# A change to a kernel

A Trainium2 kernel in raw Bass. Each change is traced through the code before it is run; then its result is given, and at the end why.

## The inputs

From the reference program:

~~~python
kernel_name = 'mk_seq_postln_d2_jaxref_r8_61a16f'
~~~

The reference program's inputs, by name, type and shape:

~~~text
L0_attn_hidden_states: float32 [4, 1024, 128]
L0_attn_Wq: float32 [128, 128]
L0_attn_Wk: float32 [128, 128]
L0_attn_Wv: float32 [128, 128]
L0_attn_conv_q: float32 [128, 4]
L0_attn_conv_k: float32 [128, 4]
L0_attn_conv_v: float32 [128, 4]
L0_attn_Wb: float32 [4, 128]
L0_attn_Wmix: float32 [4, 128]
L0_attn_norm_w: float32 [32]
L0_attn_Wo: float32 [128, 128]
L0_ffn_router_w: float32 [8, 128]
L0_ffn_w1: float32 [8, 256, 128]
L0_ffn_w2: float32 [8, 128, 256]
L1_attn_a_param: float32 [128]
L1_attn_w_in: float32 [8, 16, 16]
L1_attn_w_a: float32 [8, 16, 16]
L1_ffn_w1_w: float32 [512, 128]
L1_ffn_w1_s: float32 [512]
L1_ffn_w2_w: float32 [512, 128]
L1_ffn_w2_s: float32 [512]
L1_ffn_h1_w: float32 [512, 512]
L1_ffn_h1_s: float32 [512]
L1_ffn_h2_w: float32 [512, 512]
L1_ffn_h2_s: float32 [512]
L1_ffn_w3_w: float32 [128, 512]
L1_ffn_w3_s: float32 [128]
~~~

## The kernel

This version passes the check below. Parts that the changes do not touch are left out, as marked.

~~~python
from contextlib import ExitStack
import numpy as np
import concourse.bass as bass
import concourse.mybir as mybir
from concourse.alu_op_type import AluOpType as ALU
F32 = mybir.dt.float32
F32R = mybir.dt.float32r
U32 = mybir.dt.uint32
ACT = mybir.ActivationFunctionType
AX = mybir.AxisListType
B, L, D = 4, 1024, 128
NH, DK, C = 4, 32, 32
TOK = 128
NT = L // TOK
W = B * TOK
CN = TOK // C
CT = B * CN
NC = NT * CT
TAPS = 4
HALO = TAPS - 1
E, HID = 8, 256
HC = HID // 128
FF = 512
FC = FF // 128
LN_EPS, RMS_EPS, L2_EPS = 1e-5, 1e-5, 1e-6
WF = 2 * FF + 2 * FC * FF + FC * 128
WM = 2 * E * HID
WCH = WF // NT
SK, SQ, SV, SATT, SKT, SVT = range(6)
NPACK = 6
C_ID, C_MEAN, C_HEAD, C_CAUSAL, C_EYE, C_SEL = 0, 128, 256, 384, 416, 448
N_CONST = C_SEL + E
V_S1, V_S2, V_HS1, V_HS2, V_S3, V_NORM, V_AP = 0, 4, 8, 12, 16, 17, 18
V_EPS, V_L2E, N_VEC = 19, 20, 21
def build(nc, io):
    ctx = ExitStack()
    with ctx:
# ... lines 38 to 45 left out
        def sb(name, shape, dt=F32):
            at = top[0]
            top[0] += cols(shape)
            return over(name, shape, dt, at)
# ... lines 50 to 54 left out
        vec = sb("vec", [128, N_VEC])
# ... lines 56 to 72 left out
        x3 = sb("x3", [128, W]); x3h = sb("x3h", [128, W], F32R); x3l = sb("x3l", [128, W], F32R)
        acc = sb("acc", [128, W])
        gb = sb("gb", [128, 2, W]); yg = sb("yg", [128, 2, W]); hf = sb("hf", [128, 2, W])
        a1, a2, a3, a4, a5, oT = (sb(n, [128, W]) for n in ("a1", "a2", "a3", "a4", "a5", "oT"))
        temps = top[0]
        m1, m2, m3, m4 = (sb(n, [128, W]) for n in ("m1", "m2", "m3", "m4"))
        f1, f2, f3 = (sb(n, [128, W]) for n in ("f1", "f2", "f3"))
        pk = sb("pk", [128, CT, NPACK, C])
        xt = sb("xt", [128, B, TOK + HALO])
# ... lines 82 to 88 stand in the diff
        ws = sb("ws", [128, WCH])
        at_fa = top[0]
        fah = sb("fah", [128, FC, W], F32R); fal = sb("fal", [128, FC, W], F32R)
        at_fb = top[0]
        fbh = sb("fbh", [128, FC, W], F32R); fbl = sb("fbl", [128, FC, W], F32R)
        at_wm = top[0]
        wmh = sb("wmh", [128, WM], F32R); wml = sb("wml", [128, WM], F32R)
        wfh = sb("wfh", [128, WF], F32R); wfl = sb("wfl", [128, WF], F32R)
# ... lines 97 to 110 left out
        bank = [ps(f"bank{i}") for i in range(8)]
        t1, t2, t3, t4, t5 = a1, a2, a3, a4, a5
        O_G, O_U, O_H1, O_H2, O_W3 = 0, FF, 2 * FF, 2 * FF + FC * FF, 2 * FF + 2 * FC * FF
# ... lines 114 to 126 left out
        S = {n: sem(n) for n in names}
# ... lines 128 to 135 left out
        def after(name, n):
            return S[name], n + (1 if name in START else 0)
        block = ctx.enter_context(nc.Block())
        V, A, P, G = nc.vector, nc.scalar, nc.tensor, nc.gpsimd
        def rep(ap, axis, n):
            shape = list(ap.shape)
            shape[axis] = n
            return ap.broadcast_to(shape)
        def heads(n):
            return rep(cst[:, C_HEAD:C_HEAD + 128].rearrange("p (o h c) -> p o h c", o=1, h=NH), 1, n)
        def f32(ap):
# ... lines 147 to 169 stand in the diff
                sp.dma_start(xt[:, :, :], io["xh"][:, bass.ds(t * B, B), :]).then_inc(S["x_in"], 16)
            def load_tile(t):
                sp.wait_ge(*after("y1", t))
                load_x(t)
                sp.wait_ge(*after("o_ready", t))
                sp.dma_start(pk[:, :, 1:, :], io["pack"][:, bass.ds(t * CT, CT), :, :]).then_inc(S["pk_loaded"], 16)
                sp.dma_start(tb[:, :, :, :].rearrange("p b n c -> p (b n) c"),
                             io["tt"][:, bass.ds(t * CT, CT), :]).then_inc(S["tb_in"], 16)
            def store_out(t):
                sp.wait_ge(*after("x4", t + 1))
                sp.dma_start(io["out"][:, bass.ds(t * W, W)], f1[:, :]).then_inc(S["out_stored"], 16)
# ... lines 181 to 183 left out
            sp.dma_start(vec[:, :], io["vec"]).then_inc(S["w_in"], 16)
# ... lines 185 to 188 left out
            with sp.Fori(0, NT) as t:
# ... lines 190 to 193 left out
                sp.dma_start(xt[:, :, :], io["xh"][:, bass.ds((t + 1) * B, B), :]).then_inc(S["x_in"], 16)
                sp.wait_ge(*after("gram_read", 2 * t + 2))
                sp.dma_start(io["pack"][:, bass.ds(t * CT, CT), :, :], pk[:, :, 1:, :]).then_inc(S["pk_stored"], 16)
            sp.wait_ge(*after("qkv_proj", 3 * NT))
            sp.dma_start(stg[:, :], io["wm"]).then_inc(S["wm_in"], 16)
            sp.wait_ge(S["tt_read"], 8)
# ... lines 200 to 211 stand in the diff
        @block.tensor
        def _(pe):
            def mm(out, lhsT, rhs, start=True, stop=True, skip=False):
                return P.matmul(out, lhsT, rhs, start=start, stop=stop, skip_group_check=skip)
            def mm3(out, wh, wl, xh, xl, start=True, stop=True):
                mm(out, wh, xl, start=start, stop=False)
                mm(out, wl, xh, start=False, stop=False)
                return mm(out, wh, xh, start=False, stop=stop)
            def flat(ap):
                return ap.rearrange("p h c -> p (h c)")
            def project(t):
                pe.wait_ge(S["x_in"], 16 * t + 16)
                pe.wait_ge(*after("bt_ready", t))
                mm(by_seq(bank[3][:, :]), wsm[:, 0, :], xv).then_inc(S["beta_proj"], 1)
# ... lines 226 to 275 left out
            pe.wait_ge(*after("ws_lo", NT))
            def mean_product(n, t, src, bk):
                pe.wait_ge(*after("y" + n, t + 1))
                mm(bank[bk][:, :], mean_w, src[:, :]).then_inc(S["mu" + n], 1)
            def var_product(n, t, src, bk):
                pe.wait_ge(S["sq" + n], t + 1)
                mm(bank[bk][:, :], mean_w, src[:, :]).then_inc(S["var" + n], 1)
            def delta_wu(t, n):
                pe.wait_ge(S["texp_ready"], CN * t + n + 1)
# ... lines 285 to 291 stand in the diff
                k = CN * t + n
                pe.wait_ge(*after("wu_ready", k + 1))
                pe.wait_ge(*after("qp_step", 2 * k))
                for b in range(B):
                    i = mm(bank[1][:, b * 64:(b + 1) * 64], flat(spread[:, 2 * b, :, :]),
                           flat(pk[:, b * CN + n, SATT:SKT + 1, :]))
                i.then_inc(S["m4_done"], 1)
                pe.wait_ge(*after("o_copied", k))
                for b in range(B):
                    mm(bank[2][:, b * 64:(b + 1) * 64], flat(spread[:, 2 * b + 1, :, :]),
                       flat(pk[:, b * CN + n, SATT:SKT + 1, :]), start=b == 0, stop=False, skip=True)
            def delta_state(t, n):
                k = CN * t + n
                pe.wait_ge(*after("qp_step", 2 * k + 2))
                pe.wait_ge(*after("s_ready", k))
                for b in range(B):
                    i = mm(bank[2][:, b * 64:(b + 1) * 64], flat(sexp[:, b, :, :]),
                           flat(qpc[:, b, :, :]), start=False, stop=b == B - 1, skip=True)
# ... lines 310 to 317 stand in the diff
            def gate_rows(t, e):
                pe.wait_ge(*after("gt_ready", t + 1))
                pe.wait_ge(*after("gb_ready", E * t + e))
                mm(bank[7][:, :], sel[0:40, e:e + 1].broadcast_to([40, 128]), gtT[0:40, :]).then_inc(S["gbp_done"], 1)
            def down(t, e):
                pe.wait_ge(*after("lo0", E * t + e + 1))
                pe.wait_ge(*after("yg_ready", E * t + e))
                for c in range(HC):
# ... lines 326 to 368 stand in the diff
                g, u = O_G + c * 128, O_U + c * 128
                mm3(bank[o][:, :], wfh[:, g:g + 128], wfl[:, g:g + 128], x3h[:, :], x3l[:, :]).then_inc(S["g_done"], 1)
                pe.wait_ge(*after("glu_f", FC * f + max(c - 1, 0)))
                mm3(bank[o + 1][:, :], wfh[:, u:u + 128], wfl[:, u:u + 128], x3h[:, :], x3l[:, :]).then_inc(S["u_done"], 1)
            def hidden(f, o, base, xh, xl, ready, done):
                for c in range(FC):
                    if o == 0:
                        pe.wait_ge(*(after(ready, FC * f + c + 1)))
                    w = base + c * FF + o * 128
# ... lines 378 to 393 stand in the diff
                if a is not None:
                    pe.wait_ge(S["osq_done"], a + 1)
                    pe.wait_ge(*after("o_copied", CN * a + CN))
                    mm(bank[2][:, :], head_w, a2[:, :]).then_inc(S["oss_done"], 1)
                if f is not None:
                    glu(f, 2)
                if m is not None:
                    var_product("2", m, m2, 1)
                if f is not None:
                    glu(f, 3)
                    pe.wait_ge(*after("g_act", FC * f + FC - 1))
                    hidden(f, 0, O_H1, fah, fal, "fa_ready", "h1_done")
# ... lines 406 to 411 stand in the diff
                    mm(bank[0][:, :], wsm[:, 3, :], x2[:, :]).then_inc(S["lru_proj"], 1)
                    mm(bank[1][:, :], wsm[:, 4, :], x2[:, :]).then_inc(S["lru_proj"], 1)
                if f is not None:
                    hidden(f, 1, O_H1, fah, fal, "fa_ready", "h1_done")
# ... lines 416 to 436 left out
                if f is not None:
                    hidden(f, 1, O_H2, fbh, fbl, "fb_ready", "h2_done")
                    hidden(f, 2, O_H2, fbh, fbl, "fb_ready", "h2_done")
                if a is not None:
                    pe.wait_ge(S["gate_ready"], a + 1)
                    for b in range(B):
                        i = mm(bank[3][0:E, b * TOK:(b + 1) * TOK], gate[:, b, :], ident)
# ... lines 444 to 455 stand in the diff
            schedule(pe, dense, tails)
        @block.scalar
        def _(act):
            eps = vec[:, V_EPS:V_EPS + 1]
            l2e = vec[:, V_L2E:V_L2E + 1]
            act.wait_ge(S["w_in"], 32)
            act.wait_ge(S["sp_step"], 1)
            A.activation(spv[:, 1:2], spv[:, 0:1], ACT.Exp, scale=-1.0).then_inc(S["sp_step"], 1)
            act.wait_ge(S["wtap_f"], 1)
            A.activation(wtaph[:, :, :, :], wtap[:, :, :, :], ACT.Copy).then_inc(S["wtap_hi"], 1)
            with act.Fori(0, NT) as t:
                dst = [t3, t4, t5]
                for m in range(3):
                    act.wait_ge(*after("qkv_proj", 3 * t + m + 1))
                    act.wait_ge(*after("qn_done", t) if m < 2 else after("v_done", t))
                    A.activation(dst[m][:, :], bank[m][:, :], ACT.Silu).then_inc(S["qkv_act"], 1)
# ... lines 472 to 484 left out
                for m in range(2):
                    act.wait_ge(*after("rs_ln", 2 * t + m + 1))
                    A.activation(hf[:, m, :], hf[:, m, :], ACT.Exp, scale=-0.5).then_inc(S["rs_act"], 1)
            for g in range(8):
                act.wait_ge(S["kkt_done"], g + 1)
                A.activation(apm[:, 4 * g:4 * g + 4, :, :].rearrange("p j h i -> p (j h i)"), bank[g % 2][:, :],
                             ACT.Copy).then_inc(S["kkt_read"], 1)
            act.wait_ge(S["wm_in"], 16)
            act.wait_ge(S["tt_done"], 8)
            for g in range(2):
                c = slice(g * WM // 2, (g + 1) * WM // 2)
                A.activation(wmh[:, c], stg[:, c], ACT.Copy).then_inc(S["wm_hi"], 1)
            def square(n, t, src, dst):
                act.wait_ge(*after("d" + n, t + 1) if n in "134" else (S["d" + n], t + 1))
                A.activation(dst[:, :], src[:, :], ACT.Square).then_inc(S["sq" + n], 1)
            def rstd_ln(n, t, bk, dst):
                act.wait_ge(S["var" + n], t + 1)
                A.activation(dst[:, :], bank[bk][:, :], ACT.Ln, bias=eps).then_inc(S["rs" + n], 1)
# ... lines 503 to 541 stand in the diff
                A.activation(gb[:, c % 2, :], bank[4 + 2 * (c % 2)][:, :], ACT.Silu,
                             scale=vec[:, V_S1 + c:V_S1 + c + 1]).then_inc(S["g_act"], 1)
            def gelu(f, o, done, acted, v, free, n):
                act.wait_ge(S[done], FC * f + o + 1 + (1 if done in START else 0))
                act.wait_ge(*after(free, n))
                A.activation(hf[:, o % 2, :], bank[4 + o][:, :], ACT.Gelu, scale=vec[:, v + o:v + o + 1])\
                    .then_inc(S[acted], 1)
            def gelu1(f, o):
                if o < 2:
                    gelu(f, o, "h1_done", "h1_act", V_HS1, "fa_ready", FC * f + 3 + o)
                else:
                    gelu(f, o, "h1_done", "h1_act", V_HS1, "fb_ready", FC * f + o - 1)
            def gelu2(f, o):
                if o < 2:
# ... lines 556 to 563 stand in the diff
                if A_:
                    act.wait_ge(*after("o_ready", a + 1))
                    A.activation(a2[:, :], a1[:, :], ACT.Square).then_inc(S["osq_done"], 1)
                if F_:
                    silu(f, 1)
                if M_:
                    square("2", m, m1, m2)
# ... lines 571 to 584 stand in the diff
                    act.wait_ge(S["x2"], m + 1)
                    act.wait_ge(S["lru_proj"], 2 * m + 1)
# ... lines 587 to 592 stand in the diff
                    A.activation(m3[:, :], m2[:, :], ACT.Exp, scale=spv[:, 10:11], bias=spv[:, 10:11])\
                        .then_inc(S["lru_a"], 1)
                    act.wait_ge(S["lru_m"], m + 1)
# ... lines 596 to 617 stand in the diff
                    gelu2(f, 1)
                if A_:
                    act.wait_ge(S["tk3"], a + 1)
                    A.activation(gw[:, :, 0], gw[:, :, 1], ACT.Tanh, scale=0.5).then_inc(S["th_done"], 1)
                if F_:
# ... lines 623 to 626 left out
        def _(pool):
# ... lines 628 to 631 left out
            G.tensor_tensor(wtap[:, :, :, :], rep(wqkv[:, :, :].rearrange("p m (o n) -> p m o n", o=1), 2, TAPS),
                            conv[:, :, :, :], ALU.mult).then_inc(S["wtap_f"], 1)
# ... lines 634 to 636 left out
            with pool.Fori(0, NT) as t:
# ... lines 638 to 644 left out
                G.tensor_tensor(wfl[:, cs], ws[:, :], f32(wfh[:, cs]), ALU.subtract).then_inc(S["ws_lo"], 1)
            pool.wait_ge(S["kkt_read"], 8)
            pool.wait_ge(S["tinit"], 2)
            for j in range(C - 1):
# ... lines 649 to 654 left out
                G.tensor_tensor(m, a, r, ALU.mult).then_inc(S["tg_mul"], 1)
                pool.wait_ge(S["tg_mul"], j + 1)
                o = tpm[:, 3:4, j + 1:C, 0:k]
                G.tensor_tensor(o, o, m, ALU.subtract).then_inc(S["tg_step"], 1)
            pool.wait_ge(S["wm_hi"], 1)
# ... lines 660 to 678 stand in the diff
                            if e == 1:
                                pool.wait_ge(*after("y2", m))
                            else:
# ... lines 682 to 698 stand in the diff
            tt, ts, stt = V.tensor_tensor, V.tensor_scalar, V.scalar_tensor_tensor
            dve.wait_ge(S["cst_in"], 16)
            V.tensor_copy(sel[0:40, :], cst[0:40, C_SEL:C_SEL + E])
            V.memset(f32(gtT[:, :]), 0.0)
            V.memset(sexp[:, :, :, :], 0.0)
            V.memset(hst[:, :], 0.0).then_inc(S["s_zero"], 1)
# ... lines 705 to 712 left out
            stt(col(0), ap, -1.0, ap, ALU.mult, ALU.max).then_inc(S["sp_step"], 1)
# ... lines 714 to 793 left out
            def centre(n, t, buf, bk):
                dve.wait_ge(S["mu" + n], t + 1)
                tt(buf[:, :], buf[:, :], bank[bk][:, :], ALU.subtract).then_inc(S["d" + n], 1)
            def scale(n, t, buf, rs, out):
                dve.wait_ge(*after("rs" + n, 2 * t + 2) if n in "34" else (S["rs" + n], 2 * t + 2))
                return tt(out[:, :], buf[:, :], rs[:, :], ALU.mult)
            def delta_spread(t, n):
                k = CN * t + n
                dve.wait_ge(*after("m2_done", k + 1))
                dve.wait_ge(*after("os_done", k))
                tt(spread[:, :, :, :], rep(bank[0][:, 0:256].rearrange("p (s o c) -> p s o c", s=8, o=1), 2, NH),
                   heads(8), ALU.mult).then_inc(S["wu_ready"], 1)
            def delta_qp(t, n):
# ... lines 807 to 809 left out
                tt(qpc[:, :, 0, :], pk[:, n:CT:CN, SQ, :], bk[:, :, 0, :], ALU.subtract).then_inc(S["qp_step"], 1)
                tt(qpc[:, :, 1, :], rep(eye.rearrange("p (o c) -> p o c", o=1), 1, B), bk[:, :, 1, :],
                   ALU.subtract).then_inc(S["qp_step"], 1)
            def delta_out(t, n):
# ... lines 814 to 819 left out
                V.tensor_copy(oT[:, :].rearrange("p (b n c) -> p b n c", b=B, n=CN)[:, :, n, :], ob[:, :, 0, :])\
                    .then_inc(S["o_copied"], 1)
            def gated(m, e):
                k = E * m + e
                dve.wait_ge(*after("dn_done", k + 1))
# ... lines 825 to 867 stand in the diff
                    V.tensor_copy(dst[:, o, :], hf[:, o % 2, :]).then_inc(S[done], 1)
                def hi1(o):
                    if F_:
                        hi(o, "h1_act", "h1_hi", fbh, "h2_done", FC * f)
# ... lines 872 to 891 stand in the diff
                    centre("2", m, m1, 0)
                if F_:
                    glu(1)
                    glu(2)
                    glu(3)
                if A_:
                    dve.wait_ge(S["ors_done"], 2 * a + 2)
                    stt(a3[:, :], a1[:, :], vec[:, V_NORM:V_NORM + 1], a5[:, :], ALU.mult, ALU.mult)\
# ... lines 900 to 905 stand in the diff
                    tt(by_seq(a1[:, :]), by_seq(bank[3][:, :]), xv, ALU.add).then_inc(S["y1"], 1)
                if M_:
                    dve.wait_ge(S["lru_t"], 2 * m + 1)
                    stt(m1[:, :], m1[:, :], 1.0, x2[:, :], ALU.add, ALU.mult).then_inc(S["lru_gx"], 1)
                    dve.wait_ge(S["lru_a"], 2 * m + 1)
                    ts(m4[:, :], m4[:, :], 1.0, -1e-19, ALU.subtract, ALU.min).then_inc(S["lru_m"], 1)
                    dve.wait_ge(S["lru_mult"], m + 1)
                    dve.wait_ge(S["lru_gx"], m + 1)
                    stt(m1[:, :], m1[:, :], 0.5, m4[:, :], ALU.mult, ALU.mult).then_inc(S["lru_b"], 1)
# ... lines 915 to 921 left out
                    V.tensor_copy(hst[:, :], m2[:, TOK - 1:W:TOK]).then_inc(S["hst_ready"], 1)
# ... lines 923 to 960 left out
                if A_:
                    dve.wait_ge(S["th_done"], a + 1)
                    ts(gw[:, :, 1], gw[:, :, 0], -0.5, 0.5, ALU.mult, ALU.add).then_inc(S["tk6"], 1)
                    dve.wait_ge(S["tk6"], 2 * a + 1)
                    ts(gw[:, :, 0], gw[:, :, 0], 0.5, 0.5, ALU.mult, ALU.add).then_inc(S["tk6"], 1)
# ... lines 966 to 971 left out
                    tt(gate[:, :, :], gt2[:, :, 0, :], gt2[:, :, 1, :], ALU.add).then_inc(S["gate_ready"], 1)
                hi2(2)
                hi2(3)
                if A_:
                    dve.wait_ge(S["gtp_done"], a + 1)
# ... lines 977 to 995 stand in the diff
    T = lambda m: np.ascontiguousarray(m.T)
    x = f("L0_attn_hidden_states")
    xp = np.pad(x, ((0, 0), (HALO, 0), (0, 0)))
    xh = np.stack([xp[b, t * TOK:t * TOK + TOK + HALO].T for t in list(range(NT)) + [NT - 1] for b in range(B)], axis=1)
# ... lines 1000 to 1002 left out
    rep = lambda m: np.repeat(m, DK, axis=0).T
# ... lines 1004 to 1020 left out
    vec = np.zeros((128, N_VEC), np.float32)
# ... lines 1022 to 1027 left out
    vec[:, V_NORM] = np.tile(f("L0_attn_norm_w"), NH)
# ... lines 1029 to 1039 left out
def program(nc, ins):
    io = {n: nc.dram_tensor(f"in_{n}", v.shape, F32, kind="ExternalInput").ap() for n, v in ins.items()}
    io["out"] = nc.dram_tensor("out_0", (128, NT * W), F32, kind="ExternalOutput").ap()
    io["pack"] = nc.dram_tensor("pack", (128, NC, NPACK - 1, C), F32, kind="Internal").ap()
    io["tt"] = nc.dram_tensor("tt", (128, NC, C), F32, kind="Internal").ap()
# ... lines 1045 to 1054 left out
~~~

## The check

Each version is built for the chip and then run in the instruction-level simulator with its race detector on. The run must end, and the outputs must be finite and agree with the reference within bounds. A version can fail by a data race, a semaphore race, a deadlock, NaN or inf, wrong values, a read of memory that it has not written, or a refusal by the build. The simulator fills memory that was never written with NaN and refuses most reads of bytes that still belong to an earlier tile. The race detector takes semaphore waits and drains, with what follows from them, as order. Queue order serves between TensorE's matmuls and transposes, except in the row-tile case below; on another engine it does not order a compute instruction's write after an earlier compute instruction's read, whatever the distance. It also counts as data races, when nothing orders them, two engines on one PSUM bank and 32-partition quadrant, reads included; two matmuls from different row tiles of one tiling mode into one bank and quadrant; and two Pool instructions in which different Q7 cores both read or both write the same 16 partitions, the cores being counted from each operand's start partition. A wait on an engine's compute instruction covers its earlier compute instructions. Most reads of SBUF or PSUM bytes last written under another tensor's name are refused, padding included.

## Change 1, to the kernel above

~~~diff
--- before.py
+++ after.py
@@ -82,7 +82,7 @@
         xv = xt[:, :, HALO:HALO + TOK]
         xth = sb("xth", [128, B, TOK + HALO], F32R); xtl = sb("xtl", [128, B, TOK + HALO], F32R)
         tb = sb("tb", [128, B, CN, C])
-        texp = sb("texp", [128, B, NH, C])
+        texp = sb("texp", [128, 2, B, NH, C])
         spread = sb("spread", [128, 8, NH, C])
         sexp = sb("sexp", [128, B, NH, DK])
         qpc = sb("qpc", [128, B, 2, C])
@@ -147,23 +147,27 @@
             return ap.bitcast(F32)
         def by_seq(ap):
             return ap.rearrange("p (b n) -> p b n", b=B)
+        LN_EXP = "natural_log_exp_and_others"
         def by_chunk(ap):
             return ap.rearrange("p (c i) -> p c i", c=CT)
         def schedule(eng, dense, tails):
             dense(None, 0, None)
-            tails(None, None, 0)
+            tails(None, None, 0, None)
             dense(0, 1, None)
-            tails(None, 0, 1)
+            tails(None, 0, 1, None)
             dense(1, 2, None)
-            with eng.Fori(1, NT - 2) as t:
-                tails(t - 1, t, t + 1)
+            tails(0, 1, 2, None)
+            dense(2, 3, 0)
+            with eng.Fori(2, NT - 2) as t:
+                tails(t - 1, t, t + 1, t - 2)
                 dense(t + 1, t + 2, t - 1)
-            tails(NT - 3, NT - 2, NT - 1)
+            tails(NT - 3, NT - 2, NT - 1, NT - 4)
             dense(NT - 1, None, NT - 3)
-            tails(NT - 2, NT - 1, None)
+            tails(NT - 2, NT - 1, None, NT - 3)
             dense(None, None, NT - 2)
-            tails(NT - 1, None, None)
+            tails(NT - 1, None, None, NT - 2)
             dense(None, None, NT - 1)
+            tails(None, None, None, NT - 1)
         @block.sync
         def _(sp):
             def load_x(t):
@@ -200,12 +204,13 @@
             sp.dma_start(io["tt"], kkc[:, :, :]).then_inc(S["tt_stored"], 16)
             sp.wait_ge(S["tt_stored"], 16)
             sp.wait_ge(*after("pk_stored", 16 * NT))
-            def dense(m, a, l):
+            def dense(m, a, f):
+                pass
+            def tails(f, m, a, l):
+                if a is not None and (not isinstance(a, int) or a < NT - 1):
+                    load_tile(a + 1)
                 if l is not None:
                     store_out(l)
-            def tails(f, m, a):
-                if a is not None and (not isinstance(a, int) or a < NT - 1):
-                    load_tile(a + 1)
             load_tile(0)
             schedule(sp, dense, tails)
             sp.wait_ge(*after("out_stored", 16 * NT))
@@ -285,7 +290,7 @@
                 pe.wait_ge(S["pk_loaded"], 16 * t + 16)
                 pe.wait_ge(*after("wu_ready", CN * t + n))
                 for b in range(B):
-                    i = mm(bank[0][:, b * 64:(b + 1) * 64], flat(texp[:, b, :, :]),
+                    i = mm(bank[0][:, b * 64:(b + 1) * 64], flat(texp[:, n % 2, b, :, :]),
                            flat(pk[:, b * CN + n, SKT:SVT + 1, :]))
                 i.then_inc(S["m2_done"], 1)
             def delta_attn(t, n):
@@ -310,8 +315,8 @@
                 i.then_inc(S["os_done"], 1)
             def up(t, e):
                 pe.wait_ge(*after("x1", t + 1))
-                pe.wait_ge(*after("gelu_done", 3 * (E * t + e)))
                 for c in range(HC):
+                    pe.wait_ge(*after("gelu_done", 3 * (E * t + e) - 1 + c if e else 3 * E * t))
                     o = O_UP + e * HID + c * 128
                     mm3(bank[4 + c][:, :], wmh[:, o:o + 128], wml[:, o:o + 128], x1h[:, :], x1l[:, :])\
                         .then_inc(S["up_done"], 1)
@@ -326,43 +331,48 @@
                     if c == 1:
                         pe.wait_ge(*after("lo1", E * t + e + 1))
                     o, s = O_DN + (e * HC + c) * 128, (e % 2) * HC + c
-                    i = mm3(bank[6][:, :], wmh[:, o:o + 128], wml[:, o:o + 128], fah[:, s, :], fal[:, s, :],
+                    i = mm3(bank[6][:, :], wmh[:, o:o + 128], wml[:, o:o + 128], fbh[:, s, :], fbl[:, s, :],
                             start=c == 0, stop=c == HC - 1)
                 i.then_inc(S["dn_done"], 1)
-            def dense(m, a, l):
-                if l is not None and m is None:
-                    mean_product("4", l, f1, 3)
-                    var_product("4", l, f2, 3)
+            def dense(m, a, f):
                 if a is not None:
                     pe.wait_ge(*after("lg_ready", a))
                     pe.wait_ge(*after("gt_ready", a))
+                    delta_wu(a, 0)
                 for e in range(E):
                     if m is not None:
+                        up(m, e)
                         if e == 0:
-                            if l is not None:
-                                pe.wait_ge(*after("y4", l + 1))
                             pe.wait_ge(*after("gt_ready", m + 1))
-                        up(m, e)
                         gate_rows(m, e)
-                    if a is not None and e % 2 == 0:
-                        delta_wu(a, e // 2)
-                    if a is not None and e % 2 == 1:
-                        delta_state(a, e // 2)
-                    if l is not None and m is not None and e == 1:
-                        mean_product("4", l, f1, 3)
-                    if l is not None and m is not None and e == 3:
-                        var_product("4", l, f2, 3)
-                    if a is not None and e == 5:
+                    if e == 0 and f is not None:
+                        output_product(f)
+                    if a is not None:
+                        (delta_state if e % 2 else delta_attn)(a, e // 2)
+                    if f is not None and e == 1:
+                        mean_product("4", f, f1, 3)
+                    if a is not None and e == 4:
                         pe.wait_ge(S["x_in"], 16 * (NT + 1) + 16 * a + 16)
-                        if l is not None:
-                            pe.wait_ge(*after("rs4", 2 * l + 1))
+                        if f is not None:
+                            pe.wait_ge(*after("d4", f + 1))
                         mm(by_seq(bank[3][:, :]), wsm[:, 1, :], xv).then_inc(S["mixl_done"], 1)
                     if m is not None and e:
                         down(m, e - 1)
-                    if a is not None and e % 2 == 0:
-                        delta_attn(a, e // 2)
+                    if a is not None and e % 2 and e < E - 1:
+                        delta_wu(a, e // 2 + 1)
+                    if f is not None and e == E - 1:
+                        if a is not None:
+                            pe.wait_ge(*after("mix_act", a + 1))
+                        var_product("4", f, f2, 3)
                 if m is not None:
                     down(m, E - 1)
+            def output_product(f):
+                for c in range(FC):
+                    pe.wait_ge(S["f2_ready"], FC * f + c + 1)
+                    w = O_W3 + c * 128
+                    i = mm3(bank[6][:, :], wfh[:, w:w + 128], wfl[:, w:w + 128], fah[:, c, :], fal[:, c, :],
+                            start=c == 0, stop=c == FC - 1)
+                i.then_inc(S["w3_done"], 1)
             def glu(f, c):
                 o = 4 + 2 * (c % 2)
                 pe.wait_ge(*after("g_act", FC * f + max(c - 1, 0)))
@@ -378,16 +388,16 @@
                     i = mm3(bank[4 + o][:, :], wfh[:, w:w + 128], wfl[:, w:w + 128], xh[:, c, :], xl[:, c, :],
                             start=c == 0, stop=c == FC - 1)
                 i.then_inc(S[done], 1)
-            def tails(f, m, a):
+            def tails(f, m, a, l):
                 if f is not None:
+                    last = f + 2 if m is not None else NT
                     pe.wait_ge(*after("x3_ready", f + 1))
-                    pe.wait_ge(*after("y4", f))
-                    last = f + 2 if f is not m and m is not None else NT
                     pe.wait_ge(*after("gelu_done", 3 * E * last))
                     glu(f, 0)
                 if m is not None:
                     mean_product("2", m, m1, 0)
                 if f is not None:
+                    pe.wait_ge(*after("y4", f))
                     pe.wait_ge(*after("gb_ready", E * last))
                     pe.wait_ge(*after("yg_ready", E * last))
                     glu(f, 1)
@@ -406,6 +416,8 @@
                     pe.wait_ge(*after("g_act", FC * f + FC))
                 if a is not None:
                     pe.wait_ge(S["og_done"], a + 1)
+                    if l is not None:
+                        pe.wait_ge(*after("rs4", 2 * l + 1))
                     mm(bank[3][:, :], wsm[:, 2, :], a3[:, :]).then_inc(S["wo_done"], 1)
                 if m is not None:
                     pe.wait_ge(S["x2"], m + 1)
@@ -444,12 +456,7 @@
                     i.then_inc(S["gtp_done"], 1)
                 if f is not None:
                     hidden(f, 3, O_H2, fbh, fbl, "fb_ready", "h2_done")
-                    for c in range(FC):
-                        pe.wait_ge(S["f2_ready"], FC * f + c + 1)
-                        w = O_W3 + c * 128
-                        i = mm3(bank[4][:, :], wfh[:, w:w + 128], wfl[:, w:w + 128], fah[:, c, :], fal[:, c, :],
-                                start=c == 0, stop=c == FC - 1)
-                    i.then_inc(S["w3_done"], 1)
+                    pe.wait_ge(S["h2_act"], FC * f + FC)
                 if m is not None:
                     pe.wait_ge(*after("d3", m + 1))
                     pe.wait_ge(*after("rs3", 2 * m + 1))
@@ -503,39 +510,32 @@
             def rstd_exp(n, t, dst):
                 act.wait_ge(*after("rs" + n, 2 * t + 1) if n in "34" else (S["rs" + n], 2 * t + 1))
                 A.activation(dst[:, :], dst[:, :], ACT.Exp, scale=-0.5).then_inc(S["rs" + n], 1)
-            def dense(m, a, l):
-                if m is None and l is not None:
-                    square("4", l, f1, f2)
-                    rstd_ln("4", l, 3, f3)
-                    rstd_exp("4", l, f3)
-                if m is None and a is not None:
-                    act.wait_ge(S["mixl_done"], a + 1)
-                    A.activation(a4[:, :], bank[3][:, :], ACT.Tanh, scale=0.5).then_inc(S["mix_act"], 1)
-                if m is None:
-                    return
+            def dense(m, a, f):
                 for e in range(E):
-                    k = E * m + e
-                    s = (e % 2) * HC
-                    act.wait_ge(S["up_done"], HC * k + 1)
-                    act.wait_ge(*after("lo0", k))
-                    A.activation(hf[:, 0, :], bank[4][:, :], ACT.Gelu).then_inc(S["gelu_done"], 1)
-                    act.wait_ge(*after("dn_done", E * m + max(e - 1, 0)))
-                    A.activation(fah[:, s, :], bank[4][:, :], ACT.Gelu).then_inc(S["gelu_done"], 1)
-                    act.wait_ge(S["up_done"], HC * k + 2)
-                    act.wait_ge(*after("lo1", k))
-                    A.activation(hf[:, 1, :], bank[5][:, :], ACT.Gelu).then_inc(S["gelu_done"], 1)
-                    act.wait_ge(S["gbp_done"], k + 1)
-                    act.wait_ge(*after("yg_ready", E * m + max(e - 1, 0)))
-                    A.activation(gb[:, e % 2, :], bank[7][:, :], ACT.Copy).then_inc(S["gb_ready"], 1)
-                    if l is not None and e == 2:
-                        square("4", l, f1, f2)
-                    if l is not None and e == 4:
-                        rstd_ln("4", l, 3, f3)
-                        rstd_exp("4", l, f3)
-                    if a is not None and e == 6:
+                    if m is not None:
+                        k = E * m + e
+                        s = (e % 2) * HC
+                        act.wait_ge(S["up_done"], HC * k + 1)
+                        act.wait_ge(*after("lo0", k))
+                        if e == 0 and f is not None:
+                            act.wait_ge(S["f2_ready"], FC * f + 3)
+                        A.activation(hf[:, 0, :], bank[4][:, :], ACT.Gelu).then_inc(S["gelu_done"], 1)
+                        act.wait_ge(*after("dn_done", E * m + max(e - 1, 0)))
+                        A.activation(fbh[:, s, :], bank[4][:, :], ACT.Gelu).then_inc(S["gelu_done"], 1)
+                        act.wait_ge(S["up_done"], HC * k + 2)
+                        act.wait_ge(*after("lo1", k))
+                        if e == 0 and f is not None:
+                            act.wait_ge(S["f2_ready"], FC * f + 4)
+                        A.activation(hf[:, 1, :], bank[5][:, :], ACT.Gelu).then_inc(S["gelu_done"], 1)
+                        act.wait_ge(S["gbp_done"], k + 1)
+                        act.wait_ge(*after("yg_ready", E * m + max(e - 1, 0)))
+                        A.activation(gb[:, e % 2, :], bank[7][:, :], ACT.Copy).then_inc(S["gb_ready"], 1)
+                    if a is not None and e == 5:
                         act.wait_ge(S["mixl_done"], a + 1)
                         act.wait_ge(*after("x1", a))
                         A.activation(a4[:, :], bank[3][:, :], ACT.Tanh, scale=0.5).then_inc(S["mix_act"], 1)
+                    if f is not None and e == 3:
+                        square("4", f, f1, f2)
             def silu(f, c):
                 act.wait_ge(S["g_done"], FC * f + c + 1)
                 act.wait_ge(*after("glu_f", FC * f + max(c - 1, 0)))
@@ -556,8 +556,8 @@
                     gelu(f, o, "h2_done", "h2_act", V_HS2, "fb_ready", FC * f + 3 + o)
                 else:
                     gelu(f, o, "h2_done", "h2_act", V_HS2, "f2_ready", FC * f + o - 1)
-            def tails(f, m, a):
-                F_, M_, A_ = f is not None, m is not None, a is not None
+            def tails(f, m, a, l):
+                F_, M_, A_, L_ = f is not None, m is not None, a is not None, l is not None
                 if F_:
                     act.wait_ge(*after("yg_ready", E * (f + 2 if M_ else NT)))
                     silu(f, 0)
@@ -571,14 +571,20 @@
                 if F_:
                     silu(f, 2)
                     silu(f, 3)
+                if A_ or M_ or L_:
+                    A.preload_act_table_set(LN_EXP)
                 if A_:
                     act.wait_ge(S["oss_done"], a + 1)
                     A.activation(a5[:, :], bank[2][:, :], ACT.Ln, scale=1.0 / DK, bias=eps).then_inc(S["ors_done"], 1)
                     act.wait_ge(S["ors_done"], 2 * a + 1)
                     A.activation(a5[:, :], a5[:, :], ACT.Exp, scale=-0.5).then_inc(S["ors_done"], 1)
+                if L_:
+                    rstd_ln("4", l, 3, f3)
                 if M_:
                     rstd_ln("2", m, 1, m3)
                     rstd_exp("2", m, m3)
+                if L_:
+                    rstd_exp("4", l, f3)
                 if F_:
                     gelu1(f, 0)
                 if M_:
@@ -587,6 +593,11 @@
                     A.activation(m1[:, :], bank[0][:, :], ACT.Tanh, scale=0.5).then_inc(S["lru_t"], 1)
                     act.wait_ge(S["lru_proj"], 2 * m + 2)
                     A.activation(m2[:, :], bank[1][:, :], ACT.Tanh, scale=0.5).then_inc(S["lru_t"], 1)
+                if F_:
+                    gelu1(f, 1)
+                if A_ or M_:
+                    A.preload_act_table_set(LN_EXP)
+                if M_:
                     act.wait_ge(S["lru_t"], 2 * m + 2)
                     A.activation(m4[:, :], m2[:, :], ACT.Exp, scale=spv[:, 11:12], bias=spv[:, 11:12])\
                         .then_inc(S["lru_a"], 1)
@@ -596,22 +607,19 @@
                     A.activation(m4[:, :], m4[:, :], ACT.Ln, scale=-1.0).then_inc(S["lru_l"], 1)
                     act.wait_ge(S["lru_l"], m + 1)
                     A.activation(m4[:, :], m4[:, :], ACT.Exp, scale=0.5).then_inc(S["lru_mult"], 1)
-                if F_:
-                    gelu1(f, 1)
                 if A_:
                     square("1", a, a1, a2)
-                if F_:
-                    gelu1(f, 2)
-                if A_:
                     rstd_ln("1", a, 3, a4)
                     rstd_exp("1", a, a4)
                 if F_:
+                    gelu1(f, 2)
                     gelu1(f, 3)
                 if M_:
                     square("3", m, m1, m2)
                 if F_:
                     gelu2(f, 0)
                 if M_:
+                    A.preload_act_table_set(LN_EXP)
                     rstd_ln("3", m, 1, m3)
                     rstd_exp("3", m, m3)
                 if F_:
@@ -660,19 +668,18 @@
             G.tensor_tensor(wml[:, 0:WM // 2], stg[:, 0:WM // 2], f32(wmh[:, 0:WM // 2]), ALU.subtract)\
                 .then_inc(S["wm_lo"], 1)
             pool.wait_ge(S["tt_stored"], 16)
-            def dense(m, a, l):
+            def t_spread(a, n):
+                pool.wait_ge(S["tb_in"], 16 * a + 16)
+                pool.wait_ge(*after("m2_done", CN * a + max(n - 1, 0)))
+                G.tensor_tensor(texp[:, n % 2, :, :, :], rep(tb[:, :, n:n + 1, :], 2, NH), heads(B), ALU.mult)\
+                    .then_inc(S["texp_ready"], 1)
+            def dense(m, a, f):
                 for e in range(E):
-                    if a is not None and e % 2 == 0:
-                        n = e // 2
-                        pool.wait_ge(S["tb_in"], 16 * a + 16)
-                        pool.wait_ge(*after("m2_done", CN * a + n))
-                        G.tensor_tensor(texp[:, :, :, :], rep(tb[:, :, n:n + 1, :], 2, NH), heads(B), ALU.mult)\
-                            .then_inc(S["texp_ready"], 1)
                     if m is not None:
                         k = E * m + e
                         pool.wait_ge(S["hi1"], k + 1)
                         s = (e % 2) * HC + 1
-                        G.tensor_tensor(fal[:, s, :], hf[:, 1, :], f32(fah[:, s, :]), ALU.subtract)\
+                        G.tensor_tensor(fbl[:, s, :], hf[:, 1, :], f32(fbh[:, s, :]), ALU.subtract)\
                             .then_inc(S["lo1"], 1)
                         if e:
                             pool.wait_ge(*after("yg_ready", k))
@@ -682,17 +689,27 @@
                                 pool.wait_ge(*after("acc_ready", (E - 1) * m + e - 1))
                             G.tensor_tensor(acc[:, :], (x1 if e == 1 else acc)[:, :], yg[:, (e - 1) % 2, :], ALU.add)\
                                 .then_inc(S["acc_ready"], 1)
-            def tails(f, m, a):
-                if f is None:
-                    return
-                for o in range(FC):
-                    pool.wait_ge(S["h1_hi"], FC * f + o + 1)
-                    G.tensor_tensor(fbl[:, o, :], hf[:, o % 2, :], f32(fbh[:, o, :]), ALU.subtract)\
-                        .then_inc(S["fb_ready"], 1)
-                for o in range(FC):
-                    pool.wait_ge(S["h2_hi"], FC * f + o + 1)
-                    G.tensor_tensor(fal[:, o, :], hf[:, o % 2, :], f32(fah[:, o, :]), ALU.subtract)\
-                        .then_inc(S["f2_ready"], 1)
+                    if a is not None and e in (1, 3):
+                        t_spread(a, e // 2 + 2)
+            def tails(f, m, a, l):
+                if f is not None:
+                    for c in range(FC):
+                        pool.wait_ge(S["glu_hi"], FC * f + c + 1)
+                        G.tensor_tensor(fal[:, c, :], hf[:, c % 2, :], f32(fah[:, c, :]), ALU.subtract)\
+                            .then_inc(S["fa_ready"], 1)
+                    for o in range(FC):
+                        pool.wait_ge(S["h1_hi"], FC * f + o + 1)
+                        G.tensor_tensor(fbl[:, o, :], hf[:, o % 2, :], f32(fbh[:, o, :]), ALU.subtract)\
+                            .then_inc(S["fb_ready"], 1)
+                    for o in range(FC):
+                        pool.wait_ge(S["h2_hi"], FC * f + o + 1)
+                        G.tensor_tensor(fal[:, o, :], hf[:, o % 2, :], f32(fah[:, o, :]), ALU.subtract)\
+                            .then_inc(S["f2_ready"], 1)
+                if a is not None and (not isinstance(a, int) or a < NT - 1):
+                    t_spread(a + 1, 0)
+                    t_spread(a + 1, 1)
+            t_spread(0, 0)
+            t_spread(0, 1)
             schedule(pool, dense, tails)
         @block.vector
         def _(dve):
@@ -825,43 +842,68 @@
                 dve.wait_ge(*after("gb_ready", k + 1))
                 dve.wait_ge(*after("acc_ready", (E - 1) * m + max(e - 1, 0)))
                 tt(yg[:, e % 2, :], bank[6][:, :], gb[:, e % 2, :], ALU.mult).then_inc(S["yg_ready"], 1)
-            def dense(m, a, l):
-                if m is None and l is not None:
-                    centre("4", l, f1, 3)
-                    scale("4", l, f1, f3, f1).then_inc(S["x4"], 1)
+            def dense(m, a, f):
+                if a is not None:
+                    delta_spread(a, 0)
                 for e in range(E):
                     if m is not None:
                         k = E * m + e
                         s = (e % 2) * HC
                         dve.wait_ge(*after("gelu_done", 3 * k + 2))
                         dve.wait_ge(*after("dn_done", E * m + max(e - 1, 0)))
-                        tt(fal[:, s, :], hf[:, 0, :], f32(fah[:, s, :]), ALU.subtract).then_inc(S["lo0"], 1)
+                        tt(fbl[:, s, :], hf[:, 0, :], f32(fbh[:, s, :]), ALU.subtract).then_inc(S["lo0"], 1)
                         dve.wait_ge(*after("gelu_done", 3 * k + 3))
-                        V.tensor_copy(fah[:, s + 1, :], hf[:, 1, :]).then_inc(S["hi1"], 1)
-                    if a is not None and e % 2 == 0:
-                        delta_spread(a, e // 2)
+                        V.tensor_copy(fbh[:, s + 1, :], hf[:, 1, :]).then_inc(S["hi1"], 1)
+                    if a is not None:
+                        (delta_out if e % 2 else delta_qp)(a, e // 2)
+                    if e == 0 and f is not None:
+                        dve.wait_ge(*after("w3_done", f + 1))
+                        dve.wait_ge(*after("out_stored", 16 * f))
+                        stt(f1[:, :], bank[6][:, :], vec[:, V_S3:V_S3 + 1], x3[:, :], ALU.mult, ALU.add)\
+                            .then_inc(S["y4"], 1)
+                    if e == 0:
+                        x = m - 1 if m is not None else f + 1 if f is not None else NT
+                        if not isinstance(x, int) or 0 <= x < NT:
+                            if f is not None:
+                                dve.wait_ge(*after("y4", f + 1))
+                            scale("3", x, m1, m3, x3).then_inc(S["x3_hi"], 1)
+                            dve.wait_ge(S["x3_hi"], 2 * x + 1)
+                            V.tensor_copy(x3h[:, :], x3[:, :]).then_inc(S["x3_hi"], 1)
+                            dve.wait_ge(S["x3_hi"], 2 * x + 2)
+                            tt(x3l[:, :], x3[:, :], f32(x3h[:, :]), ALU.subtract).then_inc(S["x3_ready"], 1)
+                    if e == 2 and f is not None:
+                        centre("4", f, f1, 3)
                     if m is not None and e:
                         gated(m, e - 1)
-                    if a is not None:
-                        (delta_out if e % 2 else delta_qp)(a, e // 2)
-                    if m is not None and l is not None and e == 2:
-                        centre("4", l, f1, 3)
-                    if m is not None and l is not None and e == 5:
-                        scale("4", l, f1, f3, f1).then_inc(S["x4"], 1)
-            def tails(f, m, a):
-                F_, M_, A_ = f is not None, m is not None, a is not None
+                    if a is not None and e % 2 and e < E - 1:
+                        delta_spread(a, e // 2 + 1)
+                if a is not None:
+                    vT = pk[:, :, SV, :]
+                    dve.wait_ge(*after("o_copied", CN * a + CN))
+                    tt(by_chunk(a3[:, :]), by_chunk(oT[:, :]), vT, ALU.subtract).then_inc(S["mix_o"], 1)
+                    dve.wait_ge(*after("mix_act", a + 1))
+                    dve.wait_ge(S["mix_o"], 2 * a + 1)
+                    stt(a3[:, :], a4[:, :], 1.0, a3[:, :], ALU.add, ALU.mult).then_inc(S["mix_o"], 1)
+                    dve.wait_ge(S["mix_o"], 2 * a + 2)
+                    stt(by_chunk(a1[:, :]), by_chunk(a3[:, :]), 0.5, vT, ALU.mult, ALU.add).then_inc(S["o_ready"], 1)
+                if m is not None:
+                    gated(m, E - 1)
+                    dve.wait_ge(*after("acc_ready", (E - 1) * (m + 1)))
+                    dve.wait_ge(*after("yg_ready", E * (m + 1)))
+                    tt(m1[:, :], acc[:, :], yg[:, (E - 1) % 2, :], ALU.add).then_inc(S["y2"], 1)
+            def tails(f, m, a, l):
+                F_, M_, A_, L_ = f is not None, m is not None, a is not None, l is not None
                 def glu(c):
                     k = FC * f + c
                     dve.wait_ge(*after("g_act", k + 1))
                     dve.wait_ge(S["u_done"], k + 1)
                     if c == 0:
                         dve.wait_ge(*after("lo1", E * (f + 2 if M_ else NT)))
+                    dve.wait_ge(*after("fa_ready", FC * f + max(c - 1, 0)))
                     stt(hf[:, c % 2, :], bank[5 + 2 * (c % 2)][:, :], vec[:, V_S2 + c:V_S2 + c + 1],
                         gb[:, c % 2, :], ALU.mult, ALU.mult).then_inc(S["glu_f"], 1)
                     dve.wait_ge(*after("glu_f", k + 1))
                     V.tensor_copy(fah[:, c, :], hf[:, c % 2, :]).then_inc(S["glu_hi"], 1)
-                    dve.wait_ge(S["glu_hi"], k + 1)
-                    tt(fal[:, c, :], hf[:, c % 2, :], f32(fah[:, c, :]), ALU.subtract).then_inc(S["fa_ready"], 1)
                 def hi(o, acted, done, dst, used, n):
                     dve.wait_ge(S[acted], FC * f + o + 1)
                     dve.wait_ge(*after(used, n))
@@ -872,20 +914,6 @@
                 def hi2(o):
                     if F_:
                         hi(o, "h2_act", "h2_hi", fah, "h1_done", FC * f + FC)
-                if A_:
-                    vT = pk[:, :, SV, :]
-                    dve.wait_ge(*after("o_copied", CN * a + CN))
-                    tt(by_chunk(a3[:, :]), by_chunk(oT[:, :]), vT, ALU.subtract).then_inc(S["mix_o"], 1)
-                    dve.wait_ge(*after("mix_act", a + 1))
-                    dve.wait_ge(S["mix_o"], 2 * a + 1)
-                    stt(a3[:, :], a4[:, :], 1.0, a3[:, :], ALU.add, ALU.mult).then_inc(S["mix_o"], 1)
-                    dve.wait_ge(S["mix_o"], 2 * a + 2)
-                    stt(by_chunk(a1[:, :]), by_chunk(a3[:, :]), 0.5, vT, ALU.mult, ALU.add).then_inc(S["o_ready"], 1)
-                if M_:
-                    gated(m, E - 1)
-                    dve.wait_ge(*after("acc_ready", (E - 1) * (m + 1)))
-                    dve.wait_ge(*after("yg_ready", E * (m + 1)))
-                    tt(m1[:, :], acc[:, :], yg[:, (E - 1) % 2, :], ALU.add).then_inc(S["y2"], 1)
                 if F_:
                     glu(0)
                 if M_:
@@ -900,6 +928,8 @@
                         .then_inc(S["og_done"], 1)
                 if M_:
                     scale("2", m, m1, m3, x2).then_inc(S["x2"], 1)
+                if L_:
+                    scale("4", l, f1, f3, f1).then_inc(S["x4"], 1)
                 hi1(0)
                 if A_:
                     dve.wait_ge(S["wo_done"], a + 1)
@@ -977,19 +1007,6 @@
                     V.tensor_copy(gtT[0:E, :], bank[3][0:E, :]).then_inc(S["gt_hi"], 1)
                     dve.wait_ge(S["gt_hi"], a + 1)
                     tt(gtT[32:32 + E, :], bank[3][0:E, :], f32(gtT[0:E, :]), ALU.subtract).then_inc(S["gt_ready"], 1)
-                if F_:
-                    dve.wait_ge(*after("w3_done", f + 1))
-                    dve.wait_ge(*after("out_stored", 16 * f))
-                    stt(f1[:, :], bank[4][:, :], vec[:, V_S3:V_S3 + 1], x3[:, :], ALU.mult, ALU.add)\
-                        .then_inc(S["y4"], 1)
-                if M_:
-                    if F_:
-                        dve.wait_ge(*after("y4", f + 1))
-                    scale("3", m, m1, m3, x3).then_inc(S["x3_hi"], 1)
-                    dve.wait_ge(S["x3_hi"], 2 * m + 1)
-                    V.tensor_copy(x3h[:, :], x3[:, :]).then_inc(S["x3_hi"], 1)
-                    dve.wait_ge(S["x3_hi"], 2 * m + 2)
-                    tt(x3l[:, :], x3[:, :], f32(x3h[:, :]), ALU.subtract).then_inc(S["x3_ready"], 1)
             schedule(dve, dense, tails)
 def _layout(a):
     f = lambda n: np.asarray(a[n], dtype=np.float32)
~~~

### Trace

1. The hunks, in order.
- `texp` gains a slot dimension (2 KiB more).
- `schedule` passes `f` to `dense` and `l` to `tails`, peels t = 1, and adds a last `tails`.
- SP: `store_out` moves into `tails`.
- PE: `delta_wu` reads slot `n % 2`; `up` waits per column; `down` reads `fbh/fbl`; the W3 product goes to bank 6 in `dense`; mean4, mixl and var4 move on bank 3.
- PE tails: y4 and rs4 waits move; an `h2_act` wait is added.
- ACT: expert activations go to `fbh`; square 4 moves to e=3, mix tanh to e=5, rs4 to tails; table preloads; GELUs reordered.
- Pool: `t_spread` runs ahead; lo1 goes to `fbl`; `fal` for GLU moves to Pool.
- DVE: lo0/hi1 go to `fbl/fbh`; y4, x3, o_ready and y2 go to `dense`; x4 goes to tails.

2. Schedule with NT=8. Dense calls are (–,0,–), (0,1,–), (1,2,–), (2,3,0), then the loop t=2..5 gives (3,4,1)..(6,7,4), then (7,–,5), (–,–,6), (–,–,7). Tails are (–,–,0,–), (–,0,1,–), (0,1,2,–), the loop (1,2,3,0)..(4,5,6,3), (5,6,7,4), (6,7,–,5), (7,–,–,6), (–,–,–,7). Every f in a dense call was f of the tails just before, and becomes l of the next. Each index occurs once.

3. x3 index. `x = m - 1 if m is not None else f + 1 ...` gives -1 skipped, 0, 1, the loop 2..5, 6, 7, then 8 skipped; the first dense gives NT, skipped. tails(0,1,2) waits for x3_ready 1, which dense(1,2,–) supplied. The count holds.

4. texp. Slot n%2 was last read by wu(n-2). `m2_done, CN*a + max(n-1,0)` for a=1: n=0 and 1 need 4 (all of tile 0), n=2 needs 5 (wu(0)), n=3 needs 6 (wu(1)). Pool issues n=2 at e=1 and n=3 at e=3; PE uses them at e=3 and e=5. Tile a+1's first two wait for `tb_in`, from load_tile(a+1) in SP tails(a), which needs y1 and o_ready of a. No event in tails(a) needs Pool after its `f2_ready` work. Can SP overwrite `tb` while Pool reads? It waits for o_ready, after all four deltas. Closed.

5. Delta order. DVE begins with spread(0), fed by PE `delta_wu(a, 0)`. PE attn(0) waits for wu_ready k+1, and DVE qp(0) follows. State at odd e waits for qp_step 2k+2; then wu(n+1) waits for wu_ready CN*t+n+1. `spread` is rewritten after `os_done, k`, which covers attn(n-1). Bank 0 and 1 use at the dense start follows tails' `d3` and `rs3` waits plus `lg_ready` and `gt_ready`. Closed, except that the omitted middle of PE tails cannot be read.

6. Bank 6, the new use. Could the W3 product overwrite h2's third result? PE first waits for `h2_act, FC*f + FC`, covering ACT's reads of banks 4 to 7. DVE reads bank 6 for y4 at e=0. `down(m,0)` rewrites bank 6 at e=1; its own waits (lo0, lo1, yg_ready 8m) do not cover y4, because lo0 and hi1 precede it on DVE. PE passes `mean_product("4", f, f1, 3)` first at e=1, and that waits for y4 f+1. The order exists. With m None, the next tails' glu(f,1) follows `after("y4", f)`.

7. Banks 4 and 5. Expert e>0, c=0 waits for 3k-1: both bank-4 GELUs of the previous expert. c=1 waits for 3k. At e=0 it waits for 24t, and h2_act covers the tails. Bank 7 gate rows are covered likewise. glu in the tails waits for gelu_done, gb_ready and yg_ready at the full tile count. Closed.

8. Bank 3. Mean4 at e=1 comes after gt_ready. Mixl at e=4 waits for d4 f+1, the centre's read. Var4 at e=7 waits for mix_act a+1. Wo in tails waits for rs4 2l+1, the Ln read. For a None, dense(–,–,6) mean4 after the Ln of 5: y4 for 6 waits for out_stored 16·6, the store waits for x4 of 5, and x4 waits for rs4. Ordered.

9. fbh/fbl. ACT writes slot 0 at e=0 after `up_done`; PE issued `up` after hidden h2, so a matmul completion covers those reads. Slots two experts back are covered by dn_done 8m+e-1. In tails DVE's hi1 writes `fbh` waiting only for h2_done FC*f: are the `down` reads covered? DVE waited for dn_done of the last expert in gated(m,7), now at the dense end, and h1_act also follows PE's later work. Pool's lo1 reads are covered by lo1 8(f+2) in glu(0). Closed.

10. fah/fal. GLU of f writes them after output_product(f-1); DVE waited for w3_done f in the preceding dense. Pool's `fal` write waits for glu_hi, so it inherits that. hi2 waits for h1_done FC*f+4.

11. hf. In glu, c=2 waits for fa_ready 4f+1 and c=3 for 4f+2; Pool waited for glu_hi, which covers DVE's own copy. gelu1(0) and (1) wait for fa_ready 4f+3 and 4f+4. Dense e=0 waits for f2_ready 4f+3 before hf[0] and 4f+4 before hf[1]. If f is None, lo0 and lo1 cover the prior dense. fa_ready is raised by Pool alone after the change in the printed code. Closed.

12. Moved DVE work. x3 is overwritten after y4 read it: `dve.wait_ge(*after("y4", f + 1))`. x3h/x3l readers are PE glus before w3_done. m1 is read by x3 and rewritten by y2 in the same dense; the wait for x3_hi 2x+1 covers that read. m3 is next written after var2, which follows y2. y2 waits for acc_ready 7(m+1), and Pool does seven adds. a1's old ACT readers are covered by mix_act, since ACT waited x1 a; a3's old PE reader is covered by the wo_done wait.

13. f1 to f3. y4 waits for out_stored 16f, so f1 is free. centre at e=2 waits for mu4, raised after y4. Square at e=3 needs d4; PE var4 at e=7 follows. f2's old var4 read precedes the mean4 that centre awaited. f3's previous x4 read is covered by the y4 chain. f1's scaling waits for rs4 2l+2.

14. Deadlock in dense(t+1,t+2,t-1). PE e=0: up, gate_rows, W3 (f2_ready from tails), attn (DVE's first spread). DVE: lo0, hi1, qp, y4, x3. PE e=1: state, mean4, down(0), wu(1). DVE e=1: out, gated(0), spread(1). ACT e=5 tanh needs mixl at PE e=4, which needs d4 at DVE e=2. Var4 at e=7 needs ACT e=5. DVE's end waits for mix_act. Every edge points back.

15. Deadlock in tails. SP waits for y1 before storing l; x4 precedes y1 on DVE and waits for rs4, which ACT issues before rs2's Exp. ACT's gelu1(1) precedes the lru exponentials and needs PE's hidden 1, issued right after lru_proj. rs1 now precedes gelu1(2). Could var1 need gelu1(2)? It was already independent of gelu1(3); the PE lines between are omitted, and H1 products depend on `fa_ready` rather than on those GELUs. No cycle shows.

16. Build. Operands stay float32 or float32r; Pool's new operands are all SBUF. `preload_act_table_set` has no printed precedent; the set holds exp and ln, and the Trainium skill (ScalarE: Activation LUTs) names `natural_log_exp_and_others` as a real set. A space sum cannot be formed; growth is 2 KiB.

17. No fault found. The riskiest access is down(m,0)'s rewrite of bank 6 after the y4 read, ordered by mean4's y4 wait ahead of it on PE. What remains is the omitted tails lines, the preload call and the space. The forecast is a pass.

Verdict before the run: it passes the check (chance of passing: 79 in 100).

### Result

The version passed the check.

## Why change 1 passed

A near version failed with a data race:

~~~text
RaceCondition: Single-core race (core 0)
WRITE(x3_70) without proper synchronization with prior op READ(x3_70) which is DVE instruction #494, but this WRITE is only synchronized with DVE instructions through #489.
Prior Instruction I-5613 : DVE TensorScalarPtr wait:S[out_stored]>=1 out=[dt.float32@f1_87_set:[[512, 128], [1, 512]]] in=[dt.float32@bank6_set:[[512, 128], [1, 512]], dt.float32@vec_50_set+16:[[21, 128], [1, 1]], dt.float32@x3_70_set:[[512, 128], [1, 512]]] op0=AluOpType.mult reverse0=False op1=AluOpType.add reverse1=False apply_transpose=False is_tensor_scalar_addr=False is_scalar_tensor_tensor=True is_tensor_tensor_scan=False negate_second_output=False  update:S[ln4_y]++1
[cut]
~~~

From that version to this one:

~~~diff
--- before.py
+++ after.py
@@ -865,4 +865,6 @@
                         x = m - 1 if m is not None else f + 1 if f is not None else NT
                         if not isinstance(x, int) or 0 <= x < NT:
+                            if f is not None:
+                                dve.wait_ge(*after("y4", f + 1))
                             scale("3", x, m1, m3, x3).then_inc(S["x3_hi"], 1)
                             dve.wait_ge(S["x3_hi"], 2 * x + 1)
~~~

The tightest place is `dense` on DVE at e == 0. The y4 instruction reads `x3` (`stt(f1[:, :], bank[6][:, :], ..., x3[:, :], ALU.mult, ALU.add)`), and the next one, `scale("3", x, m1, m3, x3)`, overwrites `x3` for another tile. Both are on DVE. By the check's stated rule, queue order there does not order a write after an earlier read.

What orders them is `if f is not None: dve.wait_ge(*after("y4", f + 1))`, a wait on the reader's own increment.

The near version differs only by lacking those two lines. Its message names the missing order: a WRITE of `x3_70` against a READ by DVE instruction #494, with the write synchronized only through #489. The printed prior instruction, I-5613, reads `bank6`, `vec` and `x3_70`, writes `f1` and increments `ln4_y`, which matches the y4 instruction. The message as printed does not show the writing instruction; it is likely the `scale("3", ...)` that follows.

The kernel before the change ran the same pair in `tails`, protected by the same wait under `if F_:`. Whether the unwaited pair would corrupt `x3` on a chip is not run. The Trainium skill (VectorE: DVE Perf Modes) shows a missing semaphore failing for same-engine read-after-write, but does not measure this write-after-read.

The trace in hindsight. The forecast was right. Step 12 decided it: it quotes `dve.wait_ge(*after("y4", f + 1))` as the order between the y4 read and the rewrite of `x3`, exactly the wait whose absence made the near version race. Step 17 ranked bank 6 as riskiest instead; that access is ordered too.

Step 15 is false in "rs4, which ACT issues before rs2's Exp". x4 waits for rs4 at 2l+2, the Exp, and `rstd_exp("4", l, f3)` is issued after `rstd_exp("2", m, m3)`; only the Ln comes before. No cycle follows, since x2 already precedes x4 on DVE.

Steps 5 and 15 rested partly on left-out PE lines, and step 16 left the preload call and the space open. The pass settles these for the build and the simulator.

To carry over. When a VectorE read of a buffer and the write that reuses it are moved together into another stage, check that the wait on the reader's own semaphore moves with them, because the race detector does not take VectorE queue order for a write after a read.
